# A change to a kernel

A Trainium2 kernel in raw Bass.

## The inputs

From the reference program:

~~~python
kernel_name = 'mk_decoder_preln_d4_seqx_r8_fec6e7'
~~~

The reference program's inputs, by name, type and shape:

~~~text
x: float32 [8, 256, 128]
ctx_1024: float32 [8, 512, 128]
mask_SxS2_bf1: bool [256, 512]
mask_BxS2_ik0: int32 [8, 512]
L0_attn_w_qkv: float32 [128, 3072]
L0_attn_w_out: float32 [1024, 128]
L0_attn_b_out: float32 [128]
L0_xattn_Wq: float32 [128, 128]
L0_xattn_bq: float32 [128]
L0_xattn_Wk: float32 [128, 128]
L0_xattn_bk: float32 [128]
L0_xattn_Wv: float32 [128, 128]
L0_xattn_bv: float32 [128]
L0_xattn_Wo: float32 [128, 128]
L0_xattn_bo: float32 [128]
L0_ffn_gate_w: float32 [8, 128]
L0_ffn_w13_weight: float32 [8, 512, 128]
L0_ffn_w2_weight: float32 [8, 128, 256]
L1_attn_Wq: float32 [128, 128]
L1_attn_bq: float32 [128]
L1_attn_Wk: float32 [128, 128]
L1_attn_bk: float32 [128]
L1_attn_Wv: float32 [128, 128]
L1_attn_bv: float32 [128]
L1_xattn_Wq: float32 [128, 128]
L1_xattn_bq: float32 [128]
L1_xattn_Wk: float32 [128, 128]
L1_xattn_bk: float32 [128]
L1_xattn_Wv: float32 [128, 128]
L1_xattn_bv: float32 [128]
L1_ffn_W_r: float32 [128, 128]
L1_ffn_W_k: float32 [128, 128]
L1_ffn_W_v: float32 [128, 128]
L1_ffn_mu_r: float32 [128]
L1_ffn_mu_k: float32 [128]
L2_attn_W_qkv: float32 [128, 384]
L2_attn_b_qkv: float32 [384]
L2_attn_W_proj: float32 [128, 128]
L2_attn_b_proj: float32 [128]
L2_xattn_Wq: float32 [128, 128]
L2_xattn_bq: float32 [128]
L2_xattn_Wk: float32 [128, 128]
L2_xattn_bk: float32 [128]
L2_xattn_Wv: float32 [128, 128]
L2_xattn_bv: float32 [128]
L2_xattn_Wo: float32 [128, 128]
L2_xattn_bo: float32 [128]
L2_ffn_clip_x: float32 [1]
L2_ffn_clip_down: float32 [1]
L2_ffn_w_gate: float32 [352, 128]
L2_ffn_w_up: float32 [352, 128]
L2_ffn_w_down: float32 [128, 352]
L3_attn_W_q: float32 [128, 128]
L3_attn_b_q: float32 [128]
L3_attn_W_k: float32 [128, 128]
L3_attn_b_k: float32 [128]
L3_attn_W_v: float32 [128, 128]
L3_attn_b_v: float32 [128]
L3_attn_W_o: float32 [128, 128]
L3_attn_b_o: float32 [128]
L3_xattn_Wq: float32 [128, 128]
L3_xattn_Wk: float32 [128, 128]
L3_xattn_Wv: float32 [128, 128]
L3_xattn_Wo: float32 [128, 128]
L3_xattn_Wg: float32 [128, 128]
L3_xattn_bg: float32 [128]
L3_ffn_qweights: int32 [6, 128, 128]
L3_ffn_scales: float32 [6, 128, 8]
L3_ffn_biases: float32 [6, 128]
L3_ffn_lora_a: float32 [6, 32, 128]
L3_ffn_lora_b: float32 [6, 128, 32]
L3_ffn_ln_gamma: float32 [3, 128]
L3_ffn_ln_beta: float32 [3, 128]
~~~

## The kernel

This version passes the check below. Parts that the changes do not touch are left out, as marked.

~~~python
from contextlib import ExitStack
import numpy as np
import concourse.bass as bass
from concourse import mybir
F32 = mybir.dt.float32
BF16 = mybir.dt.bfloat16
U8 = mybir.dt.uint8
I32 = mybir.dt.int32
ALU = mybir.AluOpType
ACT = mybir.ActivationFunctionType
X = mybir.AxisListType.X
ENG = mybir.EngineType
P = 128
B, S, SC, D = 8, 256, 512, 128
T = B * S
TC = B * SC
NT = 512
H, DH = 16, 8
# ... lines 19 to 29 left out
GROUPS = H // 4
HALF = PAIRS // 2
VW = 32
# ... lines 33 to 39 left out
class Signal:
    def __init__(self, ctx, nc, name):
        self.sem = ctx.enter_context(nc.semaphore(name))
        self.base = 0
    def at(self, n):
        return n + self.base
    def advance(self, n):
        self.base += n
class Signals(dict):
# ... lines 49 to 53 left out
    def advance(self, **counts):
        for name, n in counts.items():
            self[name].advance(n)
class Core:
    pass
def setup(nc, ctx, io):
# ... lines 60 to 63 left out
    c.xT = sb("xT", [P, T], F32)
# ... lines 65 to 74 left out
    c.arena = sb("arena", [P, ARENA_W], F32)
    c.small = sb("small", [P, 1024], F32)
    c.max_rows = sb("max_rows", [16, 2 * S], BF16)
    c.att_w = [sb(f"att_w{i}", [P, ATT_W], F32) for i in range(2)]
    c.ps = ctx.enter_context(nc.psum_tensor("ps", [P, 8, NT], F32))
# ... lines 80 to 86 stand in the diff
C_IDENT, C_EPS = 0, P
C_HEAD = C_EPS + 1
# ... lines 89 to 91 left out
SHIFTS = (0, 2, 1, 8, 4, 32, 16, 128, 64)
# ... lines 93 to 99 left out
        self.c, self.at = c, start
# ... lines 101 to 114 left out
def fold(v, shape):
    if len(shape) == 1:
        return v
    names = "abcdef"[:len(shape)]
    return v.rearrange(f"p ({' '.join(names)}) -> p {' '.join(names)}", **{n: k for n, k in zip(names, shape)})
# ... lines 120 to 123 left out
def keep_clock(c, pe, n, bank=7, width=NT):
    for _ in range(n):
        pe.matmul(c.ps[:, bank, 0:width], c.ident_b[:, :], c.mask_b[:, 0:width], start=True, stop=True, skip_group_check=True)
# ... lines 127 to 136 left out
class Norm:
# ... lines 138 to 152 left out
    def spread(self, pe, t):
        c, g = self.c, self.c.sig
        pe.wait_ge(g["ln_rstd"].sem, g["ln_rstd"].at(t + 1))
        norm_spread(c, pe, self.rstd[:, 4 * t:4 * t + 4], c.ps[:, self.spread_at[t], :]).then_inc(g["ln_spread"].sem, 1)
# ... lines 157 to 163 left out
    def deviation(self, act, t):
        c, g = self.c, self.c.sig
        act.wait_ge(g["ln_var"].sem, g["ln_var"].at(t + 1))
        act.activation(self.std[:, 4 * t:4 * t + 4], c.ps[:, self.var_at[t], 0:4], ACT.Sqrt,
                       bias=c.consts[:, C_EPS:C_EPS + 1]).then_inc(g["ln_std"].sem, 1)
# ... lines 169 to 173 left out
    def invert(self, dve, t):
        g = self.c.sig
        dve.wait_ge(g["ln_std"].sem, g["ln_std"].at(t + 1))
        dve.reciprocal(self.rstd[:, 4 * t:4 * t + 4], self.std[:, 4 * t:4 * t + 4]).then_inc(g["ln_rstd"].sem, 1)
# ... lines 178 to 185 left out
    def advance(self):
        self.c.sig.advance(ln_mean=4, ln_centred=4, ln_square=4, ln_var=4, ln_std=4, ln_rstd=4, ln_spread=4, ln_scaled=4)
# ... lines 188 to 252 left out
                sp.dma_start(c.xT[:, at], c.io["xT"][:, at]).then_inc(g[f"x_in{t}"].sem, 16)
# ... lines 254 to 292 left out
    g.advance(x_in0=16, x_in1=16, x_in2=16, x_in3=16, consts_in=16, mean_made=1, cleared=2, made=6)
# ... lines 294 to 298 left out
def linear_attention(c):
    nc, g, ps = c.nc, c.sig, c.ps
    cv = Carver(c)
    NB = XI // P
# ... lines 303 to 409 left out
                        pe.wait_ge(g["residual"].sem, g["residual"].at(b))
# ... lines 411 to 421 left out
                    mm.then_inc(g["fold"].sem, 1)
                    pe.wait_ge(g["folded"].sem, g["folded"].at(s))
                    pe.matmul(ps[:, 7, 0:S], folded, xst[prv], start=True, stop=True).then_inc(g["out_proj"].sem, 1)
# ... lines 425 to 433 left out
                        act.wait_ge(g["out_proj"].sem, g["out_proj"].at(s - 1))
# ... lines 435 to 460 left out
                        act.wait_ge(g["fold"].sem, g["fold"].at(s))
# ... lines 462 to 515 left out
                    dve.wait_ge(g["out_proj"].sem, g["out_proj"].at(s))
                    xb = c.xT[:, bass.ds(b * S, S)]
                    dve.scalar_tensor_tensor(xb, ps[:, 7, 0:S], bo, xb, ALU.add, ALU.add).then_inc(g["residual"].sem, 1)
            dve.wait_ge(g["cleared"].sem, g["cleared"].at(1))
            steps(ENG.DVE, step)
    g.advance(weights_in=16, cleared=1, loaded=96, made=2)
# ... lines 522 to 526 left out
W_Q, W_K, W_V = 0, P, 2 * P
W_BV, W_BQ, W_BK, W_BO = 3 * P, 4 * P, 4 * P + 1, 4 * P + 2
# ... lines 529 to 532 left out
A_SUMMED = 0
A_V = A_SUMMED + GROUPS * T
A_REST = A_V + (TC // P) * P
# ... lines 536 to 544 left out
    src = c.io[name]
# ... lines 546 to 553 left out
    at = slice(t0 * step, t1 * step)
# ... lines 555 to 560 left out
def project(c, slot, name, nk, from_ctx, key_mask, gated):
    nc, g, ps = c.nc, c.sig, c.ps
# ... lines 563 to 590 left out
    with nc.Block() as block:
# ... lines 592 to 666 left out
        def _(act):
# ... lines 668 to 672 left out
            def unit(x, u):
# ... lines 674 to 676 left out
                act.activation(part[:, 0, u * NT:(u + 1) * NT], ps[:, bank_of("rest", n), :], ACT.Identity,
                               bias=w[:, bias:bias + 1]).then_inc(g["part0"].sem, 1)
# ... lines 679 to 708 left out
        def _(dve):
            bv = w[:, W_BV:W_BV + P].unsqueeze(1)
            def subtract(x, u):
                n = units.index((x, u))
                part, bias = (qpart, W_BQ) if x == "q" else (kpart, W_BK)
# ... lines 714 to 718 left out
            def values(u):
                dve.wait_ge(g["v_proj"].sem, g["v_proj"].at(u + 1))
                bank = ps[:, bank_of("v_kept", u), :].rearrange("p (c e) -> p c e", c=4)
# ... lines 722 to 762 left out
    g.advance(qk_proj=n, v_proj=nv, part0=n, rest=n, part1=n, parts=n, v_kept=nv, stored_first=2 * STORES)
# ... lines 764 to 767 left out
        g.advance(gate_in=T // NT, gate_out=T // NT)
def load_stacks(c, sp, par, hf, q_at, k_at, nk, key_mask_at=None):
    sem = c.sig[f"stacked{par}{hf}"].sem
    prs = slice(HALF * hf, HALF * hf + HALF)
    for e in range(2):
        for stack, scratch, at, m in ((c.q_stack, c.q_scratch, q_at, S), (c.k_stack, c.k_scratch, k_at, nk)):
            sp.dma_start(stack[par][64 * e:64 * e + ROW_MASK, prs, 0:m],
                         scratch[:, :, bass.ds(at, m)].rearrange("(q e d) r t -> e (d r) q t", e=2, d=DH)[e, :, prs, :]).then_inc(sem, 16)
        if key_mask_at is not None:
            sp.dma_start(c.k_stack[par][64 * e + ROW_MASK:64 * e + ROW_MASK + 1, prs, 0:nk],
                         c.kmask_b[prs, bass.ds(key_mask_at, S)]).then_inc(sem, 16)
# ... lines 779 to 785 stand in the diff
        self.maxrow = [c.max_rows[:, i * S:i * S + S] for i in range(2)]
        self.junk = [sm[:, at:at + NT // 2].bitcast(BF16) for at in (352, 656)]
        self.mx = [fold(sm[:, 32 * i:32 * i + 32], (2, 2, 2, HALF)) for i in range(2)]
        self.m3 = [fold(sm[:, 64 + 48 * i:64 + 48 * i + 48], (2, 2, HALF, 3)) for i in range(2)]
        self.nm = [fold(sm[:, 160 + 32 * i:192 + 32 * i], (2, 2, 2, HALF)) for i in range(2)]
        self.parts = [fold(sm[:, 288 + 32 * i:320 + 32 * i].bitcast(BF16), (2, 2, 2, 2, HALF)) for i in range(2)]
        self.ones = sm[:, 640:640 + HALF]
def attend_steps(nc, engine, body, unrolled=False):
# ... lines 794 to 800 stand in the diff
            body(it, 1, True, True, True, True)
    else:
        with nc.Fori(2, B // 2, 1, engines=[engine]) as it:
# ... lines 804 to 809 stand in the diff
        self.w = c.att_w[slot]
        ring = fold(room, (4, 2, S))
        self.num, self.rec, self.quot, self.kept = ([ring[:, i, j, :] for j in range(2)] for i in range(4))
        self.den = fold(c.small[:, 912:912 + 2 * (H * S // P)], (2, H * S // P))
# ... lines 814 to 845 stand in the diff
        g = self.c.sig
        dve.wait_ge(g[f"sums_back{par}"].sem, g[f"sums_back{par}"].at(32 * half + 32))
        if self.guard:
            dve.tensor_scalar(self.den[par], self.den[par], 1e-30, None, ALU.max).then_inc(g["den_fixed"].sem, 1)
            dve.wait_ge(g["den_fixed"].sem, g["den_fixed"].at(b + 1))
# ... lines 851 to 857 stand in the diff
        done, n = self.quotient(b)
        pool.wait_ge(done.sem, done.at(n + 1))
        pool.tensor_tensor(self.quot[par], self.quot[par], c.xn[:, bass.ds(b * S, S)], ALU.mult).then_inc(g["gated"].sem, 1)
    def project(self, pe, par, b, bank):
        c, g = self.c, self.c.sig
        done, n = (g["gated"], b) if self.gated else self.quotient(b)
        pe.wait_ge(done.sem, done.at(n + 1))
        pe.matmul(c.ps[:, bank, 0:S], self.w[:, W_O:W_O + P], self.quot[par], start=True, stop=True, skip_group_check=True)\
          .then_inc(g["out_proj"].sem, 1)
    def add(self, dve, b, bank):
        c, g = self.c, self.c.sig
        dve.wait_ge(g["out_proj"].sem, g["out_proj"].at(b + 1))
# ... lines 870 to 895 stand in the diff
            g.advance(gated=B)
def attend_transfers(c, buf, outs, sp, nk, key_mask):
# ... lines 898 to 913 left out
    for s in range(B + 1):
        if 2 <= s < B:
# ... lines 916 to 933 stand in the diff
        sp.wait_ge(g[f"max_placed{hf}"].sem, g[f"max_placed{hf}"].at(32 * B))
# ... lines 935 to 943 left out
def attend_pool(c, buf, outs, pool, nch, causal=False):
# ... lines 945 to 947 left out
    def step(it, par, front, back, before, late):
        s = it * 2 + par
# ... lines 950 to 956 stand in the diff
                    pool.wait_ge(g["summed"].sem, g["summed"].at((s - 1) * GROUPS))
                pool.tensor_copy(c.v_pad[par][:, 0:nch, :, 0:DH],
                                 buf.vt[:, bass.ds(s * (SC // P), nch), :].rearrange("p c (h d) -> p c h d", h=H))\
                    .then_inc(g["v_padded"].sem, 1)
            if back and causal:
                pool.wait_ge(g["probs"].sem, g["probs"].at((s - 1) * H + i + 1))
# ... lines 963 to 978 stand in the diff
    return c.ps[0:16, 6, col:col + P].bitcast(BF16)
def turn_max(c, buf, pe, hf, s, par, first, kept):
    g = c.sig
    if kept is not None:
        pe.wait_ge(g["summed_out0"].sem, g["summed_out0"].at(kept))
# ... lines 984 to 1006 left out
def sum_waits(c, pe, grp, b, first, front, late, ready="probs", emptied="out_kept"):
    g = c.sig
    pe.wait_ge(g[ready].sem, g[ready].at(b * H + 4 * grp + 4))
    if grp == 0:
        pe.wait_ge(g["v_padded"].sem, g["v_padded"].at(b + 1))
    if not (first and grp < 2):
# ... lines 1013 to 1025 stand in the diff
    outs = Outputs(c, slot, c.xn[:, :], guard, gated)
    nch = SC // P
# ... lines 1028 to 1031 left out
    with nc.Block() as block:
# ... lines 1033 to 1039 left out
        def _(pe):
            def score_unit(i, t, s, par, first):
# ... lines 1042 to 1044 left out
                e, pr = i % 2, i // 2
# ... lines 1046 to 1052 left out
            def logit_half(i, half, prv):
                e, pr = 1 - i % 2, i // 2
                bank = 2 + 2 * (i % 2) + half
# ... lines 1056 to 1069 left out
                    mm.then_inc(g["summed"].sem, 1)
# ... lines 1071 to 1086 left out
                        pe.wait_ge(g["probs"].sem, g["probs"].at(b * H + i - 1))
# ... lines 1088 to 1114 left out
            outs.finish_pe(pe, B * NSCORE)
        @block.scalar
        def _(act):
# ... lines 1118 to 1124 stand in the diff
                s = it * 2 + par
                b = s - 1
                for i in range(H):
# ... lines 1128 to 1131 left out
                    if back:
# ... lines 1133 to 1135 left out
                        if not (first and i < 8):
                            act.wait_ge(g["summed"].sem, g["summed"].at(b * GROUPS + (i - 8) // 4 + 1))
                        bank = 2 + 2 * (i % 2)
# ... lines 1139 to 1146 stand in the diff
                    if back and i in (9, 13):
                        keep(i // 4 - 2, b)
                if not front:
                    keep(GROUPS - 2, b)
                    keep(GROUPS - 1, b)
            attend_steps(nc, ENG.Activation, step)
        @block.vector
        def _(dve):
            def step(s):
                par = s % 2
                for n in range(NSCORE):
                    i, t = n // 2, n % 2
                    hf, e, pr = i // 8, i % 2, i // 2 % HALF
                    out = buf.mx[par][:, hf, e, t, pr:pr + 1]
                    dve.wait_ge(g["scores"].sem, g["scores"].at(s * NSCORE + n + 1))
                    if masked:
                        dve.tensor_tensor_reduce(buf.junk[t], ps[:, t, :], c.mask_b[:, M_X + t * SC:M_X + (t + 1) * SC], 1.0, FLOOR,
# ... lines 1164 to 1181 stand in the diff
def attend_advance(c, nscore, loads):
    c.sig.advance(row_max=2 * B, cleared=1, scores=nscore * B, stored_q=STORES, stored_k1=STORES, stored_k2=STORES, stored_k3=STORES, maxed=nscore * B, negmax=2 * B, turned=2 * B, turned_out=2 * B,
                  logits=H * B, probs=H * B, summed=GROUPS * B, summed_out0=2 * B, summed_out1=2 * B, v_padded=B, max_rounded=2 * B,
                  max_placed0=32 * B, max_placed1=32 * B,
                  **{f"stacked{i}{j}": 16 * loads * B // 2 for i in range(2) for j in range(2)})
def attend_short(c, key_mask, slot, guard=False, gated=False):
    nc, g, ps = c.nc, c.sig, c.ps
    buf = AttendBuffers(c, False)
    outs = Outputs(c, slot, c.arena[:, A_REST + 8 * NT:A_REST + 8 * NT + 8 * S], guard, gated)
# ... lines 1191 to 1195 left out
    with nc.Block() as block:
# ... lines 1197 to 1203 left out
        def _(pe):
# ... lines 1205 to 1213 left out
            def scores(i, part, par):
                e, pr = i % 2, i // 2
                bank = 2 * (pr % 2) + e
# ... lines 1217 to 1226 left out
                    pe.wait_ge(g["probs"].sem, g["probs"].at(b * H + i - 1))
            def logits(i, part, prv):
                e, pr = 1 - i % 2, i // 2
                bank = 4 + i % 2
# ... lines 1231 to 1249 left out
                    mm.then_inc(g["summed"].sem, 1)
# ... lines 1251 to 1283 left out
            outs.finish_pe(pe, B * NSCORE)
        @block.scalar
        def _(act):
# ... lines 1287 to 1293 stand in the diff
                s = it * 2 + par
                b = s - 1
                for i in range(H):
# ... lines 1297 to 1300 left out
                    if back:
                        act.wait_ge(g["logits"].sem, g["logits"].at(b * H + i + 1))
                        if not (first and i < 8):
                            act.wait_ge(g["summed"].sem, g["summed"].at(b * GROUPS + (i - 8) // 4 + 1))
                        act.activation(buf.probs[i % 8][:, 0:3 * P], ps[:, 4 + i % 2, 0:3 * P], ACT.Exp, scale=scale)\
                           .then_inc(g["probs"].sem, 1)
# ... lines 1307 to 1313 left out
        @block.vector
# ... lines 1315 to 1321 stand in the diff
                for pr in range(H // 2):
                    hf = pr // HALF
                    if front:
                        dve.wait_ge(g["scores"].sem, g["scores"].at(s * NSCORE + pr + 1))
                        bank = 2 * (pr % 2)
# ... lines 1327 to 1329 left out
                    if front and pr % HALF == HALF - 1:
                        m, m3 = buf.mx[par][:, hf, :, :, :], buf.m3[par][:, hf, :, :, :]
                        dve.wait_ge(g["maxed"].sem, g["maxed"].at(s * NSCORE + pr + 1))
                        dve.tensor_copy(m[:, :, 0, :], m3[:, :, :, 0]).then_inc(g["over_blocks"].sem, 1)
# ... lines 1334 to 1345 stand in the diff
                        keep(0, b)
                if not front:
# ... lines 1348 to 1356 left out
def shift_attention(c, slot, name):
    nc, g, ps = c.nc, c.sig, c.ps
    w = c.att_w[slot]
    W_OUT, BIAS = 3 * P, 4 * P
# ... lines 1361 to 1372 left out
    NU = S // SU
    SB, ZB, OB = 4, 6, 7
# ... lines 1375 to 1386 left out
        at = PAD + SU * u - 2 * o
# ... lines 1388 to 1394 left out
    with nc.Block() as block:
# ... lines 1396 to 1425 left out
        def _(pe):
            def project(t):
                if t == 0:
                    pe.wait_ge(g[f"loaded{slot}"].sem, g[f"loaded{slot}"].at(16))
                pe.wait_ge(g["ln_scaled"].sem, g["ln_scaled"].at(t + 1))
                for n in range(3):
                    m = 3 * t + n
                    if m > 1:
                        pe.wait_ge(g["qkv_kept"].sem, g["qkv_kept"].at(m - 1))
                    pe.matmul(ps[:, 4 + m % 2, :], w[:, n * P:(n + 1) * P], c.xn[:, t * NT:(t + 1) * NT], start=True, stop=True)\
                      .then_inc(g["qkv_proj"].sem, 1)
# ... lines 1437 to 1466 left out
            def spread(u, h):
                n = 1 + 2 * npairs(u)
                if u + h:
                    pe.wait_ge(g["weighted"].sem, g["weighted"].at(weighted[u] + h * npairs(u)))
                for j in range(4):
                    r = slice(32 * j, 32 * j + 32)
                    mm = pe.matmul(ps[:, j, 0:(n - 1) * SU], c.consts[r, C_HEAD + P * h:C_HEAD + P * h + P],
                                   soft[u % 2][r, 1:n, :].rearrange("p o n -> p (o n)"), start=True, stop=True,
                                   skip_group_check=True)
                mm.then_inc(g["spread"].sem, 1)
            def out_start(u):
                if u:
                    pe.wait_ge(g["residual"].sem, g["residual"].at(u))
# ... lines 1480 to 1492 left out
                mm.then_inc(g["out_proj"].sem, 1)
# ... lines 1494 to 1523 left out
                act.activation(e, e, ACT.Exp, scale=scale).then_inc(g["probs"].sem, 1)
# ... lines 1525 to 1541 left out
                    dve.wait_ge(g["spread"].sem, g["spread"].at(2 * (u - 1)))
# ... lines 1543 to 1545 left out
            def divide(u):
                n = 1 + 2 * npairs(u)
                e = soft[u % 2][:, 0:n, :]
                tot, rec = (v.rearrange("p h n -> p (h n)") for v in (total, part))
                dve.wait_ge(g["probs"].sem, g["probs"].at(u + 1))
                dve.tensor_reduce(tot, e.rearrange("p o m -> p m o"), X, ALU.add).then_inc(g["summed"].sem, 1)
                dve.wait_ge(g["summed"].sem, g["summed"].at(u + 1))
                dve.reciprocal(rec, tot).then_inc(g["recip"].sem, 1)
                dve.wait_ge(g["recip"].sem, g["recip"].at(u + 1))
                dve.tensor_tensor(e, e, rec.unsqueeze(1).to_broadcast([P, n, SU]), ALU.mult).then_inc(g["normed"].sem, 1)
# ... lines 1556 to 1558 left out
                    dve.wait_ge(g["out_proj"].sem, g["out_proj"].at(u - 1))
# ... lines 1560 to 1562 left out
                dve.wait_ge(g["spread"].sem, g["spread"].at(2 * u + h + 1))
# ... lines 1564 to 1570 left out
                dve.wait_ge(g["out_proj"].sem, g["out_proj"].at(u + 1))
                x = fold(c.xT[:, :], (B, S))[:, :, SU * u:SU * (u + 1)]
                dve.scalar_tensor_tensor(x, ps[:, OB, :].rearrange("p (b n) -> p b n", b=B), w[:, BIAS + 3:BIAS + 4], x,
                                         ALU.add, ALU.add).then_inc(g["residual"].sem, 1)
# ... lines 1575 to 1595 left out
    g.advance(cleared=3, picks=4, qkv_kept=12, qkv_proj=12, scores=NU, pool_products=pool_products[-1],
              dve_products=dve_products[-1], weighted=weighted[NU], added=added[NU], less_max=NU, normed=NU, own_weighted=NU,
              own_spread=NU, spread=2 * NU, residual=NU, out_proj=NU, probs=NU, max_raw=NU, summed=NU, recip=NU)
# ... lines 1599 to 1609 left out
        self.bias = [c.small[:, 736 + B * i:736 + B * i + B] for i in range(4)]
# ... lines 1611 to 1630 left out
def batch_attention(c):
    nc, g, ps = c.nc, c.sig, c.ps
# ... lines 1633 to 1645 left out
    NU = S // SU
    SB, OB = 4, 6
# ... lines 1648 to 1650 left out
        at = slice(SU * u, SU * (u + 1))
# ... lines 1652 to 1719 left out
                mm.then_inc(g["spread"].sem, 1)
# ... lines 1721 to 1726 left out
                    pe.wait_ge(g["residual"].sem, g["residual"].at(u - 1))
# ... lines 1728 to 1735 left out
                gather(u, 1, 0, False, True).then_inc(g["out_proj"].sem, 1)
# ... lines 1737 to 1769 left out
                act.activation(soft[u % 2], soft[u % 2], ACT.Exp, scale=scale).then_inc(g["probs"].sem, 1)
# ... lines 1771 to 1783 left out
                    dve.wait_ge(g["spread"].sem, g["spread"].at(2 * (u - 1)))
# ... lines 1785 to 1788 left out
                dve.wait_ge(g["probs"].sem, g["probs"].at(u + 1))
                dve.tensor_reduce(total, e.rearrange("p o m -> p m o"), X, ALU.add).then_inc(g["summed"].sem, 1)
                dve.wait_ge(g["summed"].sem, g["summed"].at(2 * u + 1))
                dve.tensor_scalar(total, total, 1.0, None, ALU.add).then_inc(g["summed"].sem, 1)
                dve.wait_ge(g["summed"].sem, g["summed"].at(2 * u + 2))
# ... lines 1794 to 1797 left out
                dve.wait_ge(g["spread"].sem, g["spread"].at(2 * u + h + 1))
                if u > 1 and h == 0:
                    dve.wait_ge(g["out_proj"].sem, g["out_proj"].at(u - 1))
# ... lines 1801 to 1806 left out
                dve.wait_ge(g["out_proj"].sem, g["out_proj"].at(u + 1))
                x = fold(c.xT[:, :], (B, S))[:, :, SU * u:SU * (u + 1)]
                dve.tensor_tensor(x, ps[:, OB + u % 2, :].rearrange("p (b n) -> p b n", b=B), x, ALU.add)\
                   .then_inc(g["residual"].sem, 1)
# ... lines 1811 to 1830 left out
    g.advance(turn_in=48, turn_made=12, cleared=2, qkv_kept=20, qkv_proj=12, scores=NU,
              pool_products=NU * (NP - 1), dve_products=NU, weighted=2 * NU * NP, added=ADDED * NU, less_max=NU, normed=NU,
              spread=2 * NU, residual=NU, out_proj=NU, probs=NU, max_raw=NU, summed=2 * NU, recip=NU)
def wide_head_attention(c, slot):
    nc, g, ps = c.nc, c.sig, c.ps
# ... lines 1836 to 1843 left out
    pr = [cv.f32(2, SC) for _ in range(2)]
    pT = cv.f32(nch, S)
    sm = c.small
    mx, nb, sums, rec = (fold(sm[:, 4 * i:4 * i + 4], (2, 2)) for i in range(4))
# ... lines 1848 to 1858 left out
            def body(it):
                for par in range(2):
                    b = it * 2 + par
                    at = b * SC if isinstance(it, int) else sp.snap(b * SC)
                    if not isinstance(it, int):
                        wait_counted(c, sp, g["v_proj"].sem, g["v_proj"].at(b - 1))
                    sp.dma_start(csrc[par][:, :], c.io["ctxT"][:, bass.ds(at, SC)]).then_inc(g[f"src_in{par}"].sem, 16)
# ... lines 1866 to 1868 left out
            def body(it):
                for par in range(2):
                    b = it * 2 + par
                    if not isinstance(it, int):
                        pool.wait_ge(g["v_proj"].sem, g["v_proj"].at(b - 1))
                    pool.tensor_copy(qsrc[par][:, :], c.xn[:, bass.ds(b * S, S)]).then_inc(g["staged"].sem, 1)
# ... lines 1875 to 1915 left out
                            pe.wait_ge(g["probs"].sem, g["probs"].at((s - 1) * 2 + t + 1))
# ... lines 1917 to 1921 left out
                        pe.wait_ge(g["residual"].sem, g["residual"].at(b))
                    for ch in range(nch):
                        mm = pe.matmul(ps[:, 7, 0:S], v[prv][:, ch, :], pT[:, ch, :], start=(ch == 0), stop=(ch == nch - 1))
                    mm.then_inc(g["summed"].sem, 1)
# ... lines 1926 to 2000 left out
def experts(c):
# ... lines 2002 to 2016 left out
    TT = T // P
# ... lines 2018 to 2158 left out
            def body(t):
                first = isinstance(t, int)
                for n in range(U):
                    pool.wait_ge(g["gated"].sem, g["gated"].at(t * U + n + 1))
                    pool.wait_ge(g["share_out"].sem, g["share_out"].at(t * NE + n // 2 + 1))
                    pool.tensor_tensor(acts[n % 4][:, :], gated[n % 2][:, :], share_e[n // 2 % 2][:, :], ALU.mult)\
                        .then_inc(g["act_made"].sem, 1)
# ... lines 2166 to 2230 left out
def quantised_ffn(c):
    nc, g, ps = c.nc, c.sig, c.ps
    cv = Carver(c)
    NB = len(QB)
# ... lines 2235 to 2327 left out
            def body(t):
                first = isinstance(t, int)
                x = xq[:, bass.ds(t * NT, NT)]
                for n in range(U):
                    if not first:
                        pe.wait_ge(g["gated"].sem, g["gated"].at((t - 1) * U + n + 1))
                    pe.matmul(ps[:, n, :], wT[:, 0, n * P:(n + 1) * P], x, start=True, stop=True).then_inc(g["gate"].sem, 1)
                    pe.matmul(ps[:, U + n, :], wT[:, 1, n * P:(n + 1) * P], x, start=True, stop=True).then_inc(g["up"].sem, 1)
# ... lines 2336 to 2338 left out
            def body(t):
                for n in range(U):
                    act.wait_ge(g["gate"].sem, g["gate"].at(t * U + n + 1))
                    act.activation(h[:, n, bass.ds(t * NT, NT)], ps[:, n, :], ACT.Silu, scale=up_scale[:, n:n + 1])\
                       .then_inc(g["silu"].sem, 1)
# ... lines 2344 to 2373 left out
            def body(t):
                for n in range(U):
                    hb = h[:, n, bass.ds(t * NT, NT)]
                    act.activation(hb, hb, ACT.Identity, scale=rec[:, 1:2], bias=c.consts[:, C_MAGIC:C_MAGIC + 1])\
                       .then_inc(g["h_rounded"].sem, 1)
# ... lines 2379 to 2381 left out
            def body(t):
                for n in range(U):
                    hb = h[:, n, bass.ds(t * NT, NT)]
                    dve.wait_ge(g["h_rounded"].sem, g["h_rounded"].at(t * U + n + 1))
                    dve.tensor_scalar(hb, hb, MAGIC - 128.0, MAGIC + 127.0, ALU.max, ALU.min).then_inc(g["h_clipped"].sem, 1)
                dve.wait_ge(g["down"].sem, g["down"].at(t + 1))
                xt = c.xT[:, bass.ds(t * NT, NT)]
                dve.scalar_tensor_tensor(xt, ps[:, 0, :], down_scale, xt, ALU.mult, ALU.add).then_inc(g["residual"].sem, 1)
# ... lines 2390 to 2392 left out
            def body(t):
                for n in range(U):
                    pool.wait_ge(g["h_clipped"].sem, g["h_clipped"].at(t * U + n + 1))
                    pool.tensor_tensor(hq[:, n, bass.ds(t * NT, NT)], h[:, n, bass.ds(t * NT, NT)], magic, ALU.subtract).then_inc(g["h_quant"].sem, 1)
# ... lines 2397 to 2399 left out
            def body(t):
                if not isinstance(t, int):
                    pe.wait_ge(g["residual"].sem, g["residual"].at(t))
                for n in range(U):
                    pe.wait_ge(g["h_quant"].sem, g["h_quant"].at(t * U + n + 1))
                    mm = pe.matmul(ps[:, 0, :], wT[:, 2, n * P:(n + 1) * P], hq[:, n, bass.ds(t * NT, NT)],
                                   start=(n == 0), stop=(n == U - 1))
                mm.then_inc(g["down"].sem, 1)
            tiles(nc, ENG.PE, body)
    g.advance(h_rounded=U * NTI, h_clipped=U * NTI, h_quant=U * NTI, down=NTI, residual=NTI)
def lora_ffn(c):
# ... lines 2411 to 2413 left out
    NL = 6
    NB = NL // 2
# ... lines 2416 to 2648 left out
def kernel(**a):
# ... lines 2650 to 2712 left out
    for name, v in arrays.items():
        v = placed[f"in_{name}"] = np.ascontiguousarray(v)
        io[name] = nc.dram_tensor(f"in_{name}", v.shape, mybir.dt.from_np(v.dtype), kind="ExternalInput").ap()
    io["out"] = nc.dram_tensor("out", (P, T), F32, kind="ExternalOutput").ap()
# ... lines 2717 to 2719 left out
~~~

## The check

Each version is built for the chip and then run in the instruction-level simulator with its race detector on. The run must end, and the outputs must be finite and agree with the reference within bounds. A version can fail by a data race, a semaphore race, a deadlock, NaN or inf, wrong values, a read of memory that it has not written, or a refusal by the build. The simulator fills memory that was never written with NaN and refuses most reads of bytes that still belong to an earlier tile. The race detector takes semaphore waits and drains, with what follows from them, as order. Queue order serves between TensorE's matmuls and transposes, except in the row-tile case below; on another engine it does not order a compute instruction's write after an earlier compute instruction's read, whatever the distance. It also counts as data races, when nothing orders them, two engines on one PSUM bank and 32-partition quadrant, reads included; two matmuls from different row tiles of one tiling mode into one bank and quadrant; and two Pool instructions in which different Q7 cores both read or both write the same 16 partitions, the cores being counted from each operand's start partition. Most reads of SBUF or PSUM bytes last written under another tensor's name are refused, padding included.

## Change 1, to the kernel above

~~~diff
--- before.py
+++ after.py
@@ -80,7 +80,7 @@
     c.sig = Signals(ctx, nc)
     c.q_scratch = nc.dram_tensor("q_scratch", [P, NPROD, T], BF16).ap()
     c.k_scratch = nc.dram_tensor("k_scratch", [P, NPROD, TC], BF16).ap()
-    c.sum_scratch = nc.dram_tensor("sum_scratch", [B, DH + 1, H, S], F32).ap()
+    c.sum_scratch = nc.dram_tensor("sum_scratch", [B, VW, 4, GROUPS * S], F32).ap()
     c.inv_scratch = nc.dram_tensor("inv_scratch", [B, H, S], F32).ap()
     return c
 ATT_W = 3 * P + P + 4 + P + P + 1
@@ -779,7 +779,7 @@
 class AttendBuffers:
     def __init__(self, c, wide):
         sm = c.small
-        self.summed = fold(c.arena[:, A_SUMMED:A_V], (GROUPS, T))
+        self.summed = fold(c.arena[:, A_SUMMED:A_V], (B, GROUPS, S))
         self.vt = fold(c.arena[:, A_V:A_REST], (TC // P, P))
         cv = Carver(c, A_REST)
         self.probs = [cv.f32(2 * NT if wide else NT) for _ in range(8)]
@@ -794,7 +794,7 @@
     body(0, 0, True, False, False, False)
     body(0, 1, True, True, False, False)
     body(1, 0, True, True, True, False)
-    body(1, 1, True, True, True, True)
+    body(1, 1, True, True, True, False)
     if unrolled:
         for it in range(2, B // 2):
             body(it, 0, True, True, True, True)
@@ -804,6 +804,7 @@
             body(it, 0, True, True, True, True)
             body(it, 1, True, True, True, True)
     body(B // 2, 0, False, True, True, True)
+LAST, LAST_WAIT = 3, 24
 class Outputs:
     def __init__(self, c, slot, room, guard=False, gated=False):
         self.c, self.guard, self.gated = c, guard, gated
@@ -814,32 +815,32 @@
         self.den = [self.den[:, i, :] for i in range(2)]
     def quotient(self, b):
         g = self.c.sig
-        return (g["last_quotient"], b - (B - 2)) if isinstance(b, int) and b >= B - 2 else (g["quotient"], b)
+        return (g["last_quotient"], b - (B - LAST)) if isinstance(b, int) and b >= B - LAST else (g["quotient"], b)
     def store_sums(self, buf, sp, b):
         c, g = self.c, self.c.sig
         for i in range(2):
             sp.wait_ge(g[f"summed_out{i}"].sem, g[f"summed_out{i}"].at(2 * b + 2))
-        for j in range(4):
-            sp.dma_start(c.sum_scratch[b, :, GROUPS * j:GROUPS * j + GROUPS, :],
-                         buf.summed[32 * j:32 * j + DH + 1, :, b * S:(b + 1) * S]).then_inc(g["sums_stored"].sem, 16)
+        sp.dma_start(c.sum_scratch[b, :, :, :].rearrange("r j m -> j r m"), buf.summed[:, b, :, :].rearrange("p k n -> p (k n)")).then_inc(g["sums_stored"].sem, 16)
     def spread(self, sp, out, src, sem):
-        for d in range(DH):
-            sp.dma_start(out[H * d:H * d + H, :], src).then_inc(sem, 16)
+        sp.dma_start(out, src.unsqueeze(0).to_broadcast([DH, H, S])).then_inc(sem, 16)
     def load_sums(self, sp, b, last=False):
         c, g = self.c, self.c.sig
         sem = g[f"sums_back{b % 2}"].sem
-        sp.wait_ge(g["sums_stored"].sem, g["sums_stored"].at(64 * (b + 1)))
+        sp.wait_ge(g["sums_stored"].sem, g["sums_stored"].at(16 * (b + 1)))
         if b > 1:
-            sp.wait_ge(g["quotient"].sem, g["quotient"].at(b - 1))
-        sp.dma_start(self.num[b % 2], c.sum_scratch[b, 0:DH, :, :].rearrange("d q n -> (d q) n")).then_inc(sem, 16)
+            done, n = self.quotient(b - 2)
+            sp.wait_ge(done.sem, done.at(n + 1))
+        sp.dma_start(self.num[b % 2], c.sum_scratch[b, 0:DH, :, :].rearrange("d j (k n) -> (d j k) n", n=S)).then_inc(sem, 16)
         if last:
-            self.spread(sp, self.rec[b % 2], c.sum_scratch[b, DH, :, :], sem)
+            self.spread(sp, self.rec[b % 2], c.sum_scratch[b, DH, :, :].rearrange("j (k n) -> (j k) n", n=S), sem)
         else:
-            sp.dma_start(self.den[b % 2], c.sum_scratch[b, DH, :, :].rearrange("q (a n) -> (q a) n", a=P // H)).then_inc(sem, 16)
-    def spread_inverse(self, sp, b):
+            sp.dma_start(self.den[b % 2], c.sum_scratch[b, DH, :, :].rearrange("j (a n) -> (j a) n", a=P // 4)).then_inc(sem, 16)
+    def store_inverse(self, sp, b):
         c, g = self.c, self.c.sig
         sp.wait_ge(g["inverted"].sem, g["inverted"].at(b + 1))
         sp.dma_start(c.inv_scratch[b, :, :].rearrange("q (a n) -> (q a) n", a=P // H), self.den[b % 2]).then_inc(g["inv_stored"].sem, 16)
+    def spread_inverse(self, sp, b):
+        c, g = self.c, self.c.sig
         sp.wait_ge(g["inv_stored"].sem, g["inv_stored"].at(16 * (b + 1)))
         self.spread(sp, self.rec[b % 2], c.inv_scratch[b, :, :], g[f"inv_spread{b % 2}"].sem)
     def invert(self, dve, par, half, b):
@@ -851,7 +852,7 @@
         dve.reciprocal(self.den[par], self.den[par]).then_inc(g["inverted"].sem, 1)
     def divide(self, eng, par, half, done="quotient"):
         g = self.c.sig
-        eng.wait_ge(g[f"inv_spread{par}"].sem, g[f"inv_spread{par}"].at(16 * DH * half + 16 * DH))
+        eng.wait_ge(g[f"inv_spread{par}"].sem, g[f"inv_spread{par}"].at(16 * half + 16))
         eng.tensor_tensor(self.quot[par], self.num[par], self.rec[par], ALU.mult).then_inc(g[done].sem, 1)
     def gate(self, pool, par, b):
         c, g = self.c, self.c.sig
@@ -870,26 +871,33 @@
         xb = c.xT[:, bass.ds(b * S, S)]
         dve.scalar_tensor_tensor(xb, c.ps[:, bank, 0:S], self.w[:, W_BO:W_BO + 1], xb, ALU.add, ALU.add).then_inc(g["residual"].sem, 1)
     def finish_pe(self, pe, scored):
-        g = self.c.sig
+        c, g = self.c, self.c.sig
         pe.wait_ge(g["maxed"].sem, g["maxed"].at(scored))
-        self.project(pe, 0, B - 2, 0)
-        self.project(pe, 1, B - 1, 1)
+        pe.wait_ge(g["probs"].sem, g["probs"].at(H * B))
+        self.project(pe, 1, B - 3, 0)
+        self.project(pe, 0, B - 2, 1)
+        keep_clock(c, pe, LAST_WAIT, bank=3)
+        self.project(pe, 1, B - 1, 2)
     def finish_dve(self, dve):
         g = self.c.sig
-        self.divide(dve, 0, B // 2 - 1, "last_quotient")
-        self.add(dve, B - 2, 0)
-        dve.wait_ge(g["sums_back1"].sem, g["sums_back1"].at(32 * (B // 2 - 1) + 16 * (DH + 1)))
-        if self.guard:
-            dve.tensor_scalar(self.rec[1], self.rec[1], 1e-30, None, ALU.max).then_inc(g["den_fixed"].sem, 1)
-            dve.wait_ge(g["den_fixed"].sem, g["den_fixed"].at(B))
-        dve.reciprocal(self.rec[1], self.rec[1]).then_inc(g["inverted"].sem, 1)
-        dve.wait_ge(g["inverted"].sem, g["inverted"].at(B))
-        dve.tensor_tensor(self.quot[1], self.num[1], self.rec[1], ALU.mult).then_inc(g["last_quotient"].sem, 1)
-        self.add(dve, B - 1, 1)
+        def whole(par, b):
+            dve.wait_ge(g[f"sums_back{par}"].sem, g[f"sums_back{par}"].at(16 * B))
+            if self.guard:
+                dve.tensor_scalar(self.rec[par], self.rec[par], 1e-30, None, ALU.max).then_inc(g["den_fixed"].sem, 1)
+                dve.wait_ge(g["den_fixed"].sem, g["den_fixed"].at(b + 1))
+            dve.reciprocal(self.rec[par], self.rec[par]).then_inc(g["inverted"].sem, 1)
+            dve.wait_ge(g["inverted"].sem, g["inverted"].at(b + 1))
+            dve.tensor_tensor(self.quot[par], self.num[par], self.rec[par], ALU.mult).then_inc(g["last_quotient"].sem, 1)
+        self.divide(dve, 1, B // 2 - 2, "last_quotient")
+        self.add(dve, B - 3, 0)
+        whole(0, B - 2)
+        self.add(dve, B - 2, 1)
+        whole(1, B - 1)
+        self.add(dve, B - 1, 2)
     def advance(self):
         g = self.c.sig
-        g.advance(sums_stored=64 * B, sums_back0=16 * B, sums_back1=32 * (B // 2 - 1) + 16 * (DH + 1), inverted=B, inv_stored=16 * (B - 1),
-                  inv_spread0=16 * DH * (B // 2), inv_spread1=16 * DH * (B // 2 - 1), quotient=B - 2, last_quotient=2, out_proj=B, residual=B)
+        g.advance(sums_stored=16 * B, sums_back0=16 * B, sums_back1=16 * B, inverted=B, inv_stored=16 * (B - 2),
+                  inv_spread0=16 * (B // 2 - 1), inv_spread1=16 * (B // 2 - 1), quotient=B - LAST, last_quotient=LAST, out_proj=B, residual=B)
         if self.guard:
             g.advance(den_fixed=B)
         if self.gated:
@@ -916,18 +924,20 @@
             load(s, 1)
         if s:
             place(s - 1, 1)
+        if s > 2:
+            outs.store_inverse(sp, s - 3)
         if s > 1:
             outs.store_sums(buf, sp, s - 2)
         if s in (1, 2):
             store_parts(c, sp, "k", nk, s + 1, s + 2, g[f"stored_k{s + 1}"].sem)
         if 1 <= s < B - 1:
             load(s + 1, 0)
-        if s > 1:
-            outs.load_sums(sp, s - 2)
         if s < B:
             place(s, 0)
         if s > 1:
-            outs.spread_inverse(sp, s - 2)
+            outs.load_sums(sp, s - 2, s == B)
+        if s > 2:
+            outs.spread_inverse(sp, s - 3)
     outs.store_sums(buf, sp, B - 1)
     outs.load_sums(sp, B - 1, True)
     for hf in range(2):
@@ -950,7 +960,7 @@
         if back:
             attend_split(c, buf, pool, s - 1, 1, 1 - par)
         if late and not causal:
-            outs.divide(pool, 1 - par, it - 2 + par)
+            outs.divide(pool, par, it - 2)
         for i in range(H):
             if front and i == (4 if causal else 0):
                 if before:
@@ -963,16 +973,16 @@
                 diag = buf.probs[i % 8][:, 0:3 * P].rearrange("p (a n) -> p a n", a=3)[:, 0::2, :]
                 pool.affine_select(diag, diag, [[0, 2], [1, P]], ALU.is_ge, 0.0, 0, -1).then_inc(g["masked"].sem, 1)
             if late and outs.gated and i == 4:
-                outs.gate(pool, 1 - par, s - 3)
+                outs.gate(pool, par, s - 4)
             if front and i == (9 if causal else 0):
                 attend_split(c, buf, pool, s, 0, par)
         if late and not causal:
-            pool.wait_ge(g["out_kept"].sem, g["out_kept"].at(s - 2))
-            xb = c.xT[:, bass.ds((s - 3) * S, S)]
-            pool.tensor_tensor(xb, xb, outs.kept[1 - par], ALU.add).then_inc(g["residual"].sem, 1)
+            pool.wait_ge(g["out_kept"].sem, g["out_kept"].at(s - 3))
+            xb = c.xT[:, bass.ds((s - 4) * S, S)]
+            pool.tensor_tensor(xb, xb, outs.kept[par], ALU.add).then_inc(g["residual"].sem, 1)
     attend_steps(c.nc, ENG.Pool, step, causal)
     if outs.gated:
-        for b in (B - 2, B - 1):
+        for b in range(B - LAST, B):
             outs.gate(pool, b % 2, b)
 def turned_max(c, hf):
     col = (3 - hf) * P
@@ -1013,13 +1023,13 @@
         out = g[f"summed_out{grp % 2}"]
         pe.wait_ge(out.sem, out.at(b * 2 + grp // 2))
     if grp == 1 and late:
-        pe.wait_ge(g[emptied].sem, g[emptied].at(b - 1))
+        pe.wait_ge(g[emptied].sem, g[emptied].at(b - 2))
     if grp == 0 or grp == 2 and front:
         pe.wait_ge(g["turned_out"].sem, g["turned_out"].at(b * 2 + 2 + grp // 2))
 def project_late(c, outs, pe, s, par):
     out = c.sig["summed_out1"]
     pe.wait_ge(out.sem, out.at((s - 1) * 2))
-    outs.project(pe, 1 - par, s - 3, 7)
+    outs.project(pe, par, s - 4, 7)
 def attend_wide(c, masked, slot, guard=False, gated=False):
     nc, g, ps = c.nc, c.sig, c.ps
     buf = AttendBuffers(c, True)
@@ -1118,7 +1128,7 @@
             act.activation(c.small[:, 648:649], c.consts[:, C_EPS:C_EPS + 1], ACT.Exp)
             def keep(grp, b):
                 act.wait_ge(g["summed"].sem, g["summed"].at(b * GROUPS + grp + 1))
-                act.activation(buf.summed[:, grp, bass.ds(b * S, S)], ps[:, 6 + grp % 2, 0:S], ACT.Identity)\
+                act.activation(fold(buf.summed[:, bass.ds(b, 1), grp, :].rearrange("p a n -> p (a n)"), (S,)), ps[:, 6 + grp % 2, 0:S], ACT.Identity)\
                    .then_inc(g[f"summed_out{grp % 2}"].sem, 1)
             def step(it, par, front, back, before, late):
                 first = isinstance(it, int) and it == 0
@@ -1139,8 +1149,8 @@
                         act.activation(buf.probs[i % 8], ps[:, bank:bank + 2, :].rearrange("p a n -> p (a n)"), ACT.Exp,
                                        scale=scale).then_inc(g["probs"].sem, 1)
                     if late and i == 7:
-                        act.wait_ge(g["out_proj"].sem, g["out_proj"].at(s - 2))
-                        act.activation(outs.kept[1 - par], ps[:, 7, 0:S], ACT.Identity, bias=outs.w[:, W_BO:W_BO + 1])\
+                        act.wait_ge(g["out_proj"].sem, g["out_proj"].at(s - 3))
+                        act.activation(outs.kept[par], ps[:, 7, 0:S], ACT.Identity, bias=outs.w[:, W_BO:W_BO + 1])\
                            .then_inc(g["out_kept"].sem, 1)
                     if before and i in (1, 5):
                         keep(2 + i // 4, s - 2)
@@ -1164,18 +1174,18 @@
                                                  op0=ALU.add, op1=ALU.max, accum_out=out).then_inc(g["maxed"].sem, 1)
                     else:
                         dve.tensor_reduce(out, ps[:, t, :], X, ALU.max).then_inc(g["maxed"].sem, 1)
-                    if n == 22 and s > 1:
-                        outs.invert(dve, par, s // 2 - 1, s - 2)
+                    if n == 2 and s > 2:
+                        outs.invert(dve, 1 - par, (s - 3) // 2, s - 3)
                     if n % H == H - 1:
                         dve.wait_ge(g["maxed"].sem, g["maxed"].at(s * NSCORE + n + 1))
                         dve.tensor_scalar(buf.nm[par][:, hf, :, :, :], buf.mx[par][:, hf, :, :, :], FLOOR, -1.0, ALU.max, ALU.mult)\
                            .then_inc(g["row_max"].sem, 1)
             for s in range(B):
                 step(s)
-            outs.invert(dve, 0, B // 2 - 1, B - 2)
+            outs.invert(dve, 1, B // 2 - 2, B - 3)
             outs.finish_dve(dve)
     outs.advance()
-    g["out_kept"].advance(B - 2)
+    g["out_kept"].advance(B - LAST)
     if masked:
         g["half_masked"].advance(2 * H * B)
     attend_advance(c, NSCORE, LOADS)
@@ -1287,7 +1297,7 @@
             act.activation(c.small[:, 648:649], c.consts[:, C_EPS:C_EPS + 1], ACT.Exp)
             def keep(grp, b):
                 act.wait_ge(g["summed"].sem, g["summed"].at(b * GROUPS + grp + 1))
-                act.activation(buf.summed[:, grp, bass.ds(b * S, S)], ps[:, 6 + grp % 2, 0:S], ACT.Identity)\
+                act.activation(fold(buf.summed[:, bass.ds(b, 1), grp, :].rearrange("p a n -> p (a n)"), (S,)), ps[:, 6 + grp % 2, 0:S], ACT.Identity)\
                    .then_inc(g[f"summed_out{grp % 2}"].sem, 1)
             def step(it, par, front, back, before, late):
                 first = isinstance(it, int) and it == 0
@@ -1315,7 +1325,7 @@
         def _(dve):
             def keep(grp, b):
                 dve.wait_ge(g["summed"].sem, g["summed"].at(b * GROUPS + grp + 1))
-                dve.tensor_copy(buf.summed[:, grp, bass.ds(b * S, S)], ps[:, 6 + grp % 2, 0:S]).then_inc(g[f"summed_out{grp % 2}"].sem, 1)
+                dve.tensor_copy(fold(buf.summed[:, bass.ds(b, 1), grp, :].rearrange("p a n -> p (a n)"), (S,)), ps[:, 6 + grp % 2, 0:S]).then_inc(g[f"summed_out{grp % 2}"].sem, 1)
             def step(it, par, front, back, before, late):
                 s = it * 2 + par
                 b = s - 1
@@ -1334,12 +1344,12 @@
                         dve.tensor_tensor(m[:, :, 1, :], m3[:, :, :, 1], m3[:, :, :, 2], ALU.max).then_inc(g["over_blocks"].sem, 1)
                         dve.wait_ge(g["over_blocks"].sem, g["over_blocks"].at(s * 4 + 2 * (hf + 1)))
                         dve.tensor_scalar(buf.nm[par][:, hf, :, :, :], m, FLOOR, -1.0, ALU.max, ALU.mult).then_inc(g["row_max"].sem, 1)
-                    if late and pr == 2:
-                        outs.divide(dve, 1 - par, it - 2 + par)
+                    if late and pr == 1:
+                        outs.divide(dve, par, it - 2)
+                    if (late or par) and before and pr == 2:
+                        outs.invert(dve, 1 - par, it - 2 + par, s - 3)
                     if late and pr == 3:
-                        outs.add(dve, s - 3, 7)
-                    if before and pr == 5:
-                        outs.invert(dve, par, it - 1, s - 2)
+                        outs.add(dve, s - 4, 7)
                     if before and pr == 0:
                         keep(2, s - 2)
                     if back and pr == 4:
~~~

### Trace

1. The hunks in order:
- `sum_scratch` becomes [8, 32, 4, 1024].
- `summed` folds as (B, GROUPS, S).
- `attend_steps` turns `late` off for body(1, 1).
- `LAST` is 3 and `LAST_WAIT` is 24. `quotient` splits at batch 5.
- `store_sums` becomes one DMA, the spreads become one broadcast DMA each, and `load_sums` gets new views and waits. `store_inverse` is split off.
- `divide` waits for 16 per round. `finish_pe` uses banks 0, 1, 2 plus clock matmuls in bank 3. `finish_dve` handles batches 5, 6, 7. The advances change.
- The transfer loop is reordered. Pool, PE, ACT and DVE indices move from s-3 to s-4, and inverses move from s-2 to s-3. `keep` writes the new layout.

2. Does the scratch keep its head order? The store walks `"r j m -> j r m"`, so partition 32j+r goes to [r, j, :], with m = k*256+n. The numerator view `(d j k) n` gives row 16d+4j+k. The old code had head 4j+k in row 16d+head, so the rows agree. The denominator is 4 rows of 1024 cut by a=32 into 128 pieces of 32. Flat, that equals 16 rows of 256 cut by 8. `inv_scratch` reads back as 16 by 256 in the same flat order. The layout is preserved.

3. Are the extra rows 9 to 31 ever written? `keep` copies `ps[:, 6 + grp % 2, 0:S]` on all 128 partitions, as it did before, so the SBUF source is written. Those scratch rows are never read: loads take `0:DH` and `DH`.

4. Are the operands legal? The store pairs [4, 32, 1024] with [128, 1024], and the spread pairs [8, 16, 256] with [128, 256]. The element counts are 131072 and 32768 on both sides. The passing mask load already pairs [1, 4, nk] with [4, S], so unequal ranks are accepted at least in that form. The SBUF side steps partitions in dim 0 only, and a repeated source is allowed. Descriptor counts are small. The `keep` view merges a unit dimension with a 256-long run, giving [128, 256], matching PSUM.

5. Late work, first trip. With s=4 (it=2, par=0), divide(par, it-2) handles batch 0 and waits for `inv_spread0` >= 16. `spread_inverse(0)` is issued at SP s=3 after `store_inverse(0)`. That needs `inverted` >= 1, from DVE step 3 (wide n==2; short pr==2, where par=1 and before hold, half 1-2+1=0). That invert needs `sums_back0` >= 32 from `load_sums(0)` at SP s=2. No cycle.

6. Middle trip, s=6. SP does store_inverse(3), store_sums(4), place(6,0), then load_sums(4), which waits for `quotient` >= 3. Batch 2 is divided in step 6, before Pool's split of step 6 in wide and at pr==1 in short. Its `inv_spread0` >= 32 comes from SP s=5. `spread_inverse(3)` follows. DVE's invert of batch 3 in step 6 uses load_sums(3) from SP s=5. The chain points backwards.

7. Last trip, s=8. Divide handles batch 4, making `quotient` 5 = B-LAST. In short, pr==2 inverts batch 5 with half 2. In wide the explicit `outs.invert(dve, 1, 2, 5)` does so, and needs `sums_back1` >= 96, from batches 1, 3, 5. SP stores inverse 5, stores sums 6, loads batch 6 with last=True after `quotient` >= 5, and spreads inverse 5. `load_sums(7)` waits for `last_quotient` >= 1, which divide(1, 2) supplies after `inv_spread1` >= 48. No deadlock.

8. Totals. `sums_back0` = 4*32 = 128 and `sums_back1` = 128, both 16*B. `inv_stored` = 6*16. `inv_spread` is 48 each. `sums_stored` = 128. `inverted` is 6+2. `out_kept` is 5. All match `advance`.

9. Can one count be met by mixed DMAs? load(b+2) waits for quotient b, which follows the wait on `sums_back` of b. Spread b+2 comes after a wait for quotient b+1. `sums_stored` and `inv_stored` are each waited before their next DMA. The full count is required each time, as the Trainium skill's "DMA: Bandwidth & Descriptors" page demands.

10. Buffer reuse. `den[par]` is rewritten at load(b+2), SP s=b+4, while `inv_stored` for b was waited at s=b+3. `rec[0]` for batch 6 follows quotient 4, and `rec[1]` for batch 7 follows `last_quotient` 1.
- `quot[par]`: Pool's divide at s comes after its wait at s-2 for `out_kept` s-5, which covers batch s-6. Short DVE waits for `out_proj` in `add`.
- Wide DVE's divide of batch 5 writes `quot[1]`, read by PE for batch 3. The path runs from Pool step 7's `out_kept` wait, through quotient 4, load_sums(6) and spread(5), to `inv_spread1`. That closes it.
- `whole(0, 6)` follows `out_proj` >= 6, and `whole(1, 7)` follows >= 7.
- `kept[par]` is written after a projection whose quotient Pool made later than its previous read.

11. PSUM bank 7: `sum_waits` now uses b-2 = s-3, the count for batch s-4, which is the batch projected in that step. At s=4 this is 1. In short the `emptied` argument is left out of the print.

12. Tail banks. Wide ACT reads banks 2 to 5. The new `probs` >= 128 wait precedes matmuls into 2 and 3. Banks 0 and 1 are covered by `maxed`. In short, banks 0 to 3 are scores, covered by `maxed`. DVE reads bank 0 or 1 while the clock matmuls write bank 3, so there is no collision of the kind in the skill's "PSUM — Partial Sum Buffer". Bank 2 is read after `out_proj` 8.

13. Gated path: `gate(par, s-4)` waits for quotient s-4, and the tail gates 5, 6, 7 wait for `last_quotient` 1, 2, 3. `project` waits for `gated` b+1. Counts reach 8.

14. Does the new `summed` layout overlap something live? Batch 1 now occupies columns 1024 to 2047, where before it took 256 columns in each group. `store_parts` still reads key parts at SP s=1 and 2. Where those parts lie is in lines left out, so no overlap can be shown or excluded. On the printed lines, the region's writer is `keep` and its reader is `store_sums`.

15. Weighing: data order, counts, reuse and the tail all close. The riskiest new access is wide DVE's write of `quot[1]` for batch 5, closed by the `inv_spread1` wait in `divide`. The remaining doubt is the unseen placement of the key parts and the unequal-rank DMA views. The forecast is a pass.

Verdict before the run: it passes the check (chance of passing: 73 in 100).

### Result

The version passed the check.

## Why change 1 passed

A near version deadlocked:

~~~text
DeadlockException: Deadlock detected!
simulate(): machine quiescent with 40 timeline(s) still parked — deadlock:
  core 0 I-1480: parked on SemWait { wait: SyncWait { sync_type: semaphore, id: 166, ant_name: Some("sums_stored"), wait_mode: sem_ge_imm, wait_value: Some(64), wait_reg: None }, receive_overhead_ns: 0 }
  core 0 I-1688: parked on SemWait { wait: SyncWait { sync_type: semaphore, id: 176, ant_name: Some("row_max"), wait_mode: sem_ge_imm, wait_value: Some(6), wait_reg: None }, receive_overhead_ns: 35 }
[cut]
~~~

From that version to this one (the hunks that bear on the fault; 14 others are left out):

~~~diff
--- before.py
+++ after.py
@@ -826,7 +827,8 @@
         c, g = self.c, self.c.sig
         sem = g[f"sums_back{b % 2}"].sem
-        sp.wait_ge(g["sums_stored"].sem, g["sums_stored"].at(64 * (b + 1)))
+        sp.wait_ge(g["sums_stored"].sem, g["sums_stored"].at(16 * (b + 1)))
         if b > 1:
-            sp.wait_ge(g["quotient"].sem, g["quotient"].at(b - 1))
+            done, n = self.quotient(b - 2)
+            sp.wait_ge(done.sem, done.at(n + 1))
         sp.dma_start(self.num[b % 2], c.sum_scratch[b, 0:DH, :, :].rearrange("d j (k n) -> (d j k) n", n=S)).then_inc(sem, 16)
         if last:
@@ -849,5 +853,5 @@
     def divide(self, eng, par, half, done="quotient"):
         g = self.c.sig
-        eng.wait_ge(g[f"inv_spread{par}"].sem, g[f"inv_spread{par}"].at(16 * DH * half + 16 * DH))
+        eng.wait_ge(g[f"inv_spread{par}"].sem, g[f"inv_spread{par}"].at(16 * half + 16))
         eng.tensor_tensor(self.quot[par], self.num[par], self.rec[par], ALU.mult).then_inc(g[done].sem, 1)
     def gate(self, pool, par, b):
@@ -868,24 +872,31 @@
         dve.scalar_tensor_tensor(xb, c.ps[:, bank, 0:S], self.w[:, W_BO:W_BO + 1], xb, ALU.add, ALU.add).then_inc(g["residual"].sem, 1)
     def finish_pe(self, pe, scored):
-        g = self.c.sig
+        c, g = self.c, self.c.sig
         pe.wait_ge(g["maxed"].sem, g["maxed"].at(scored))
-        self.project(pe, 0, B - 2, 0)
-        self.project(pe, 1, B - 1, 1)
+        pe.wait_ge(g["probs"].sem, g["probs"].at(H * B))
+        self.project(pe, 1, B - 3, 0)
+        self.project(pe, 0, B - 2, 1)
+        keep_clock(c, pe, LAST_WAIT, bank=3)
+        self.project(pe, 1, B - 1, 2)
     def finish_dve(self, dve):
         g = self.c.sig
-        self.divide(dve, 0, B // 2 - 1, "last_quotient")
-        self.add(dve, B - 2, 0)
-        dve.wait_ge(g["sums_back1"].sem, g["sums_back1"].at(32 * (B // 2 - 1) + 16 * (DH + 1)))
-        if self.guard:
-            dve.tensor_scalar(self.rec[1], self.rec[1], 1e-30, None, ALU.max).then_inc(g["den_fixed"].sem, 1)
-            dve.wait_ge(g["den_fixed"].sem, g["den_fixed"].at(B))
-        dve.reciprocal(self.rec[1], self.rec[1]).then_inc(g["inverted"].sem, 1)
-        dve.wait_ge(g["inverted"].sem, g["inverted"].at(B))
-        dve.tensor_tensor(self.quot[1], self.num[1], self.rec[1], ALU.mult).then_inc(g["last_quotient"].sem, 1)
-        self.add(dve, B - 1, 1)
+        def whole(par, b):
+            dve.wait_ge(g[f"sums_back{par}"].sem, g[f"sums_back{par}"].at(16 * B))
+            if self.guard:
+                dve.tensor_scalar(self.rec[par], self.rec[par], 1e-30, None, ALU.max).then_inc(g["den_fixed"].sem, 1)
+                dve.wait_ge(g["den_fixed"].sem, g["den_fixed"].at(b + 1))
+            dve.reciprocal(self.rec[par], self.rec[par]).then_inc(g["inverted"].sem, 1)
+            dve.wait_ge(g["inverted"].sem, g["inverted"].at(b + 1))
+            dve.tensor_tensor(self.quot[par], self.num[par], self.rec[par], ALU.mult).then_inc(g["last_quotient"].sem, 1)
+        self.divide(dve, 1, B // 2 - 2, "last_quotient")
+        self.add(dve, B - 3, 0)
+        whole(0, B - 2)
+        self.add(dve, B - 2, 1)
+        whole(1, B - 1)
+        self.add(dve, B - 1, 2)
     def advance(self):
         g = self.c.sig
-        g.advance(sums_stored=64 * B, sums_back0=16 * B, sums_back1=32 * (B // 2 - 1) + 16 * (DH + 1), inverted=B, inv_stored=16 * (B - 1),
-                  inv_spread0=16 * DH * (B // 2), inv_spread1=16 * DH * (B // 2 - 1), quotient=B - 2, last_quotient=2, out_proj=B, residual=B)
+        g.advance(sums_stored=16 * B, sums_back0=16 * B, sums_back1=16 * B, inverted=B, inv_stored=16 * (B - 2),
+                  inv_spread0=16 * (B // 2 - 1), inv_spread1=16 * (B // 2 - 1), quotient=B - LAST, last_quotient=LAST, out_proj=B, residual=B)
         if self.guard:
             g.advance(den_fixed=B)
~~~

The place that could most easily break is the count on `sums_stored`. `store_sums` now issues one DMA per batch, worth 16, where it used to issue four worth 64. `load_sums` must therefore wait for `at(16 * (b + 1))`, and `advance` must use `sums_stored=16 * B`.

The near version already had the single store but kept `at(64 * (b + 1))`. For batch 0 SP waits for 64 after only 16 has been posted. The stores that could raise the count stand later in the same SP stream, so it never moves. This is the message's `sums_stored` wait with value 64 at I-1480. The `row_max` wait for 6 at I-1688 is likely downstream: 6 is the second half of batch 2, which DVE raises in step 2 after `invert` of batch 0 in the old order, and that `invert` waits for `sums_back0` from the stuck load.

The near version had the same kind of mismatch in two more waits. `spread` had become one DMA, while `divide` waited for `16 * DH * half + 16 * DH`, which is 128 against 16 at the first trip. That wait would have blocked next (not run). Here `16 * half + 16` matches. The old `finish_dve` also waited on `sums_back1` for `32 * (B // 2 - 1) + 16 * (DH + 1)`, which is 240 against the 128 that four batches of two DMAs post; here it is `16 * B`.

The added delay of one step also holds. `load_sums(b)` waits on `self.quotient(b - 2)`, and the last three batches use `last_quotient`. The rule, that a wait on a semaphore which only its own stream's DMAs raise must be reachable from the DMAs issued before it, comes from the code and the message.

The trace in hindsight. Steps 5 to 8 decided it: they count 32 per batch on `sums_back`, 16 per spread and 128 in all on `sums_stored`. The trace recounted the total for `sums_stored` but did not spell out the first wait, 16 for batch 0, where the near version stuck. Steps 5 to 7 rested partly on left-out PE, split and placement lines, step 11 on the unseen `emptied` argument in short, and step 14 on the unseen location of the key parts. The pass settles the build's acceptance of the DMA views of step 4 and shows no fault from the new `summed` layout on the run path. It settles nothing about a chip.

To carry over. When several DMAs on one semaphore are merged into one, recount every wait and base advance on that semaphore, starting with the first trip's wait in the stream that issues the DMAs.
